# Linear attention and routed experts, followed by a second attention layer

A Trainium2 kernel in raw Bass, and a series of changes to it. Each change is traced through the code, then its result is given.

`first_layer` walks units of two 128-row tiles through a software pipeline in which every engine runs its own `step(n, i, r)` and all but sync handle several units at different lags. Operands are kept as a rounded half and a remainder, and `mm3` adds three products of these halves on the tensor engine; the scalar engine rounds and applies activations, the vector and Pool engines form the remainders, and the sync queue loads. `sums` accumulates normalized inputs against keys in `m_ps` over one batch row of `ROW` units; when `row_closed` fires, at step ROW + 1 for row 0, the sums are split into `m2`, `kv` multiplies them by the value weights, and the product is split into `kv2` for `values`. In the pipeline, hand-overs between engines rest on semaphore waits whose counts follow from the unit, chunk or row number. `experts` and `second_layer` then run in the same style.

## The inputs

The reference program's inputs, by name, type and shape:

~~~text
L0_attn_x: float32 [8, 1024, 256]
L0_attn_W: float32 [256, 768]
L0_ffn_gate_w: float32 [8, 256]
L0_ffn_wg: float32 [8, 256, 64]
L0_ffn_wu: float32 [8, 256, 64]
L0_ffn_wd: float32 [8, 64, 256]
L1_attn_W_qkv: float32 [256, 768]
L1_attn_W_out: float32 [256, 256]
L1_attn_b_out: float32 [256]
L1_ffn_attn_mask: bool [1024, 1024]
L1_ffn_Wg: float32 [256, 16]
L1_ffn_Wq: float32 [16, 256, 64]
L1_ffn_bq: float32 [16, 64]
L1_ffn_Wkv: float32 [16, 256, 128]
L1_ffn_bkv: float32 [16, 128]
L1_ffn_Wo: float32 [16, 64, 256]
L1_ffn_bo: float32 [256]
L1_ffn_ln_g: float32 [256]
L1_ffn_ln_b: float32 [256]
~~~

## The kernel

This version passes the check below. Parts that the changes do not touch are left out, as marked.

~~~python
from contextlib import ExitStack
import concourse.bass as bass
from concourse import mybir
F32 = mybir.dt.float32
F32R = mybir.dt.float32r
BF16 = mybir.dt.bfloat16
I32 = mybir.dt.int32
U32 = mybir.dt.uint32
ALU = mybir.AluOpType
ACT = mybir.ActivationFunctionType
AX_X = mybir.AxisListType.X
P = 128
CT = 4
CHUNK = CT * P
CPB = 2
LN_EPS = 1e-5
Z_EPS = 1e-6
MASKED = 3.0e38
class Names:
    pass
def program(nc, x, W, gate_w, wg, wu, wd, W_qkv, W_out, b_out, ln_g, ln_b, out):
    z = Names()
# ... lines 23 to 33 left out
    z.sorted_dram = nc.dram_tensor("sorted_rows", (z.E * z.REGION, z.D), F32)
    z.expert_dram = nc.dram_tensor("expert_rows", (z.SLOTS * P, z.D), F32)
    with ExitStack() as whole:
        def sb(name, shape, dt=F32):
            return whole.enter_context(nc.sbuf_tensor(name, shape, dt))
# ... lines 39 to 68 left out
def scope(nc, ctx):
    def sb(name, shape, dt=F32):
        return ctx.enter_context(nc.sbuf_tensor(name, shape, dt))
    def ps(name, shape):
        return ctx.enter_context(nc.psum_tensor(name, shape, F32))
    def sems(names):
        return {n: ctx.enter_context(nc.semaphore(n)) for n in names.split()}
    return sb, ps, sems
def pipeline(eng, first, step, last, units, slots):
# ... lines 78 to 82 left out
    for n in range(units - slots, last + 1):
        step(n, n % slots, n // slots)
def mm3(nc, out, lhs, rhs, first, last, **kw):
    nc.tensor.matmul(out, lhs[0], rhs[0], start=first, stop=False, **kw)
    nc.tensor.matmul(out, lhs[0], rhs[1], start=False, stop=False, **kw)
    return nc.tensor.matmul(out, lhs[1], rhs[0], start=False, stop=last, **kw)
def first_layer(nc, z, W, gate_w, wg, wu, wd):
    KD, D, E, NK, NV = z.KD, z.D, z.E, z.NK, z.NV
    UT = 2
    UNITS = z.TILES // UT
    ROW = z.L // (UT * P)
    SLOTS = 2 * ROW
    CU = CT // UT
    X_SLOTS, TWO = 4, 2
    V_LAG = ROW + 2
    COUNT_LAG = CU + 1
    SCATTER_LAG = COUNT_LAG + 1
    assert UNITS % SLOTS == 0 and CU == 2 and UT * D <= 512 and NK + (CT + 1) * E <= 512
    with ExitStack() as ctx:
# ... lines 102 to 148 left out
        t_ps = ps("t1_ps", [P, KD, UT * P])
        q_ps = ps("q1_ps", [P, KD, UT * P])
        k_ps = ps("k1_ps", [P, UT, 512])
        m_ps = ps("m1_ps", [P, KD, D])
        ks_ps = ps("ks1_ps", [P, 512])
        v_ps = ps("v1_ps", [P, UT, 512])
        count_ps = k_ps[:, 0, NK:NK + (CT + 1) * E]
        g = sems("w_loaded gate_loaded moe_w_loaded blank consts gate_turned rounded split step zeroed zeros_stored "
                 "stats_done halves_met diff_squared var_found var_ready rstd_ready shift_ready xn_ready xn_rounded "
                 "xn_split t_ready t_rounded t_split k_ready k_exp k_capped k_full k_read k_rounded k_split k_added q_ready q_exp "
                 "q_capped q_full q_rounded q_split best_found ties_found ties_ranked lead_found picked counted "
                 "row_based row_masked row_found row_ready row_kept base_moved sums_done m_rounded m_split kv_ready "
                 "kv_rounded kv_split v_ready zsum_ready zinv_ready rows_ready")
        x_loaded = [ctx.enter_context(nc.semaphore(f"xa_loaded{i}")) for i in range(X_SLOTS)]
        scattered = [ctx.enter_context(nc.semaphore(f"scattered{i}")) for i in range(SLOTS)]
        block = ctx.enter_context(nc.Block())
        x_units = z.x.rearrange("b (n u p) d -> (b n) p u d", u=UT, p=P)
        def there(n, least=0):
            return not isinstance(n, int) or least <= n < UNITS
        at = lambda i, ahead: (i + ahead) % SLOTS
        def chunk_counted(n, i, r):
# ... lines 170 to 172 left out
            return None
        def row_closed(n, i, r):
            if (i - 1) % ROW == 0 and there(n - ROW - 1):
                return r * TWO + (i - 1) // ROW - 1, ((i - 1) // ROW - 1) % TWO
            return None
        run = lambda eng, first, step, last: pipeline(eng, first, step, last, UNITS, SLOTS)
        FREE = UNITS + 2 - V_LAG
# ... lines 180 to 185 left out
        SPLITS = len(weights)
        @block.sync
        def _(sp):
            def step(n, i, r):
                m = n + 5
                if there(m):
                    if there(m, X_SLOTS):
                        sp.wait_ge(g["xn_ready"], m - X_SLOTS + 1)
                    sp.dma_start(xa[:, at(i, 5) % X_SLOTS], x_units[m]).then_inc(x_loaded[at(i, 5) % X_SLOTS], 16)
                if isinstance(m, int) and m == 1:
                    sp.dma_start(w_s[:], W.rearrange("(k p) n -> p k n", p=P)).then_inc(g["w_loaded"], 16)
                    sp.dma_start(gate_s, gate_w).then_inc(g["gate_loaded"], 16)
                if isinstance(m, int) and m == 4:
                    for k in range(KD):
                        for half, src in ((0, wg), (1, wu)):
                            sp.dma_start(z.wgu[:, k, :, half * z.DE:(half + 1) * z.DE],
                                         src[:, k * P:(k + 1) * P, :].rearrange("e p d -> p e d")).then_inc(g["moe_w_loaded"], 16)
                    for half in range(2):
                        sp.dma_start(z.wdn[half * z.DE:(half + 1) * z.DE], wd.rearrange("e d h -> d e h")).then_inc(g["moe_w_loaded"], 16)
                    sp.wait_ge(g["zeroed"], 1)
                    for e in range(E):
                        sp.dma_start(z.sorted_dram.ap()[e * z.REGION:e * z.REGION + P, :], zeros).then_inc(g["zeros_stored"], 16)
# ... lines 208 to 211 left out
        def _(pe):
            def turn(n, i):
                if there(n):
                    pe.wait_ge(g["xn_ready"], n + 1)
                    if there(n, 1):
                        pe.wait_ge(g["t_split"], n)
                    for k in range(KD):
                        for t in range(UT):
                            m = nc.tensor.transpose(t_ps[:, k, t * P:(t + 1) * P], xn[:, i, t, k * P:(k + 1) * P], z.ident[:])
                    m.then_inc(g["t_ready"], 1)
            def q(n, i, r):
                if there(n):
                    pe.wait_ge(g["t_split"], n + 1)
                    if there(n, 1):
                        pe.wait_ge(g["q_full"], n)
                    closed = row_closed(n - 1, (i - 1) % SLOTS, r if i else r - 1)
                    if closed:
                        pe.wait_ge(g["kv_split"], closed[0] + 1)
                    for j in range(KD):
                        for k in range(KD):
                            m = mm3(nc, q_ps[:, j, :], [z.wq[:, a, k, j * P:(j + 1) * P] for a in range(2)],
                                    [xt2[:, i % TWO, a, k, :] for a in range(2)], j == 0 and k == 0, k == KD - 1, skip_group_check=True)
                    m.then_inc(g["q_ready"], 1)
            def keys(n, i, r):
                if there(n):
                    if there(n, 1):
                        pe.wait_ge(g["k_read"], n)
                    before = chunk_counted(n - 1, (i - 1) % SLOTS, r if i else r - 1)
                    if before:
                        pe.wait_ge(g["base_moved"], before[0] + 1)
                    for t in range(UT):
                        for k in range(KD):
                            m = mm3(nc, k_ps[:, t, 0:NK], [xt2[:, i % TWO, a, k, t * P:(t + 1) * P] for a in range(2)],
                                    [z.wkg[:, a, k, :] for a in range(2)], k == 0, k == KD - 1, skip_group_check=True)
                        if t == 0:
                            count(n, i, r)
                    m.then_inc(g["k_ready"], 1)
            def count(n, i, r):
                counted = chunk_counted(n, i, r)
# ... lines 251 to 259 left out
                        m = nc.tensor.matmul(count_ps[:, CT * E:], z.ones_b[:], pick[:, s, t, :], start=False,
                                             stop=(t == CT - 1), skip_group_check=True)
                    m.then_inc(g["counted"], 1)
            def sums(n, i, r):
                if there(n):
                    pe.wait_ge(g["xn_split"], n + 1)
                    pe.wait_ge(g["k_split"], n + 1)
                    first, last = i % ROW == 0, i % ROW == ROW - 1
                    if first and there(n, 1):
                        pe.wait_ge(g["m_split"], (r * TWO + i // ROW) * 2)
                    for t in range(UT):
                        st, en = first and t == 0, last and t == UT - 1
                        kk = [k2[:, i % TWO, a, t, :] for a in range(2)]
                        for j in range(KD):
                            m = mm3(nc, m_ps[:, j, :], [xn2[:, i % TWO, a, t, j * P:(j + 1) * P] for a in range(2)], kk,
                                    st and j == 0, en, skip_group_check=True)
                    if last:
                        pe.wait_ge(g["k_added"], 2 * n + 2)
                        for j in range(KD):
                            m = nc.tensor.matmul(ks_ps[:, 2 * j:2 * j + 2], k_sum[:, i // ROW, j * P:(j + 1) * P], z.ones[:],
                                                 start=j == 0, stop=True, skip_group_check=True)
                    m.then_inc(g["sums_done"], 1)
            def kv(n, i, r):
                closed = row_closed(n, i, r)
                if closed:
                    b, _ = closed
                    pe.wait_ge(g["m_split"], 2 * b + 2)
                    if there(n):
                        pe.wait_ge(g["q_full"], n + 1)
                    for j in range(KD):
                        for k in range(KD):
                            m = mm3(nc, q_ps[:, j, :], [m2[:, a, k, j * P:(j + 1) * P] for a in range(2)],
                                    [z.wv[:, a, k, :] for a in range(2)], j == 0 and k == 0, k == KD - 1, skip_group_check=True)
                    m.then_inc(g["kv_ready"], 1)
            def values(n, i, r):
                if there(n):
                    if i % ROW == 0:
                        pe.wait_ge(g["kv_split"], r * TWO + i // ROW + 1)
                    pe.wait_ge(g["q_split"], n + 1)
                    if by_turns(n) and n > FREE:
                        if n == FREE + 1:
                            pe.wait_ge(g["k_read"], UNITS)
                            pe.wait_ge(g["base_moved"], UNITS // CU)
                        pe.wait_ge(g["rows_ready"], UT * (n - 1))
                    elif there(n, 1):
                        pe.wait_ge(g["rows_ready"], UT * n)
                    for t in range(UT):
                        for j in range(KD):
                            m = mm3(nc, v_bank(n)[:, t, 0:NV], [qt2[:, i, a, j, t * P:(t + 1) * P] for a in range(2)],
                                    [kv2[:, i // ROW, a, j, :] for a in range(2)], j == 0, j == KD - 1)
                    m.then_inc(g["v_ready"], 1)
            def step(n, i, r):
                turn(n + 1, at(i, 1))
                if isinstance(n, int) and n == 0:
                    pe.wait_ge(g["split"], SPLITS + 6)
                q(n, i, r)
                keys(n, i, r)
                if not there(n):
                    count(n, i, r)
                sums(n - 1, at(i, -1), r if i else r - 1)
                kv(n, i, r)
                values(n - V_LAG, at(i, -V_LAG), r if i >= V_LAG else r - 1)
            pe.wait_ge(g["consts"], 6)
            pe.wait_ge(g["gate_loaded"], 16)
            for k in range(KD):
                t = nc.tensor.transpose(gate_ps[:, k], gate_s[:, k * P:(k + 1) * P], z.ident[0:E, 0:E])
            t.then_inc(g["gate_turned"], 1)
            run(pe, -1, step, UNITS - 1 + V_LAG)
        @block.scalar
        def _(act):
            def norm_apply(n, i):
                if there(n):
                    act.wait_ge(g["shift_ready"], n + 1)
                    if there(n, SLOTS):
                        act.wait_ge(scattered[i], (n - i) * (16 * UT // SLOTS))
                    for t in range(UT):
                        m = nc.scalar.activation(xn[:, i, t, :], xa[:, i % X_SLOTS, t, :], ACT.Identity,
                                                 bias=shift[:, i % X_SLOTS, t:t + 1], scale=rstd[:, i % X_SLOTS, t:t + 1])
                    m.then_inc(g["xn_ready"], 1)
            def round_xn(n, i):
                if there(n):
                    act.wait_ge(g["xn_ready"], n + 1)
                    if there(n, TWO):
                        act.wait_ge(g["sums_done"], n - TWO + 1)
                    nc.scalar.activation(xn2[:, i % TWO, 0], xn[:, i], ACT.Copy).then_inc(g["xn_rounded"], 1)
            def round_turned(n, i):
                if there(n):
                    act.wait_ge(g["t_ready"], n + 1)
                    nc.scalar.activation(xt2[:, i % TWO, 0], t_ps[:], ACT.Copy).then_inc(g["t_rounded"], 1)
            def exp_q(n, i):
                if there(n):
                    act.wait_ge(g["q_ready"], n + 1)
                    if there(n, TWO):
                        act.wait_ge(g["q_split"], n - TWO + 1)
                    nc.scalar.activation(qf[:, i % TWO], q_ps[:], ACT.Exp).then_inc(g["q_exp"], 1)
            def exp_keys(n, i):
                if there(n):
                    act.wait_ge(g["k_ready"], n + 1)
                    if there(n, TWO):
                        act.wait_ge(g["k_split"], n - TWO + 1)
                    nc.scalar.activation(kf[:, i % TWO], k_ps[:, :, 0:D], ACT.Exp).then_inc(g["k_exp"], 1)
            def round_q(n, i):
                if there(n):
                    act.wait_ge(g["q_full"], n + 1)
                    nc.scalar.activation(qt2[:, i, 0], qf[:, i % TWO], ACT.Copy).then_inc(g["q_rounded"], 1)
            def round_keys(n, i):
                if there(n):
                    act.wait_ge(g["k_full"], n + 1)
                    if there(n, TWO):
                        act.wait_ge(g["sums_done"], n - TWO + 1)
                    nc.scalar.activation(k2[:, i % TWO, 0], kf[:, i % TWO], ACT.Copy).then_inc(g["k_rounded"], 1)
            def round_sums(n, i, r):
                closed = row_closed(n, i, r)
                if closed:
                    act.wait_ge(g["sums_done"], n - 1)
                    nc.scalar.activation(m2[:, 0], m_ps[:], ACT.Copy).then_inc(g["m_rounded"], 1)
                    nc.scalar.activation(kv2[:, closed[1], 0, :, D:NV], ks_ps[:, 0:2 * KD].rearrange("p (j c) -> p j c", c=2),
                                         ACT.Copy).then_inc(g["m_rounded"], 1)
            def round_kv(n, i, r):
                closed = row_closed(n, i, r)
                if closed:
                    act.wait_ge(g["kv_ready"], closed[0] + 1)
                    nc.scalar.activation(kv2[:, closed[1], 0, :, 0:D], q_ps[:], ACT.Copy).then_inc(g["kv_rounded"], 1)
            def scale_rows(n, i):
                if there(n):
                    act.wait_ge(g["zinv_ready"], n + 1)
                    if isinstance(n, int) and n == UNITS - 1:
                        act.wait_ge(g["zeros_stored"], 16 * E)
                    for t in range(UT):
                        nc.scalar.activation(z.res[:, bass.ds(UT * n + t, 1), :], v_bank(n)[:, t, 0:D].unsqueeze(1), ACT.Copy,
                                             scale=zinv[:, i, t:t + 1]).then_inc(g["rows_ready"], 1)
            def step(n, i, r):
                round_sums(n, i, r)
                round_turned(n + 1, at(i, 1))
                scale_rows(n - V_LAG - 1, at(i, -V_LAG - 1))
                exp_q(n, i)
                norm_apply(n + 2, at(i, 2))
                exp_keys(n, i)
                round_q(n, i)
                round_xn(n, i)
                round_keys(n, i)
                round_kv(n, i, r)
            act.wait_ge(g["w_loaded"], 16)
            for dst, src in weights:
                if src is gate_ps:
                    act.wait_ge(g["gate_turned"], 1)
                nc.scalar.activation(dst[:, 0], src, ACT.Copy).then_inc(g["rounded"], 1)
            run(act, -2, step, UNITS + V_LAG)
        @block.vector
        def _(dve):
            def norm_stats(n, i):
# ... lines 411 to 415 left out
            def meet_halves(n, i):
                if there(n):
                    s = i % X_SLOTS
                    dve.wait_ge(g["stats_done"], UT * n + UT)
                    nc.vector.tensor_tensor(pair[:, s], stats[:, s, :, 1:3], stats[:, s, :, 4:6], ALU.add).then_inc(g["halves_met"], 1)
                    nc.vector.tensor_tensor(diff[:, s], stats[:, s, :, 1], stats[:, s, :, 4], ALU.subtract).then_inc(g["halves_met"], 1)
            def square_difference(n, i):
                if there(n):
                    s = i % X_SLOTS
                    dve.wait_ge(g["halves_met"], 2 * n + 2)
                    nc.vector.scalar_tensor_tensor(diff_sq[:, s], diff[:, s], 0.25, diff[:, s], ALU.mult, ALU.mult).then_inc(g["diff_squared"], 1)
                    nc.vector.tensor_scalar(neg_mean[:, s], pair[:, s, :, 0], -0.5, None, ALU.mult)
            def variance(n, i):
                if there(n):
                    s = i % X_SLOTS
                    dve.wait_ge(g["diff_squared"], n + 1)
                    nc.vector.scalar_tensor_tensor(var[:, s], pair[:, s, :, 1], 1.0 / D, diff_sq[:, s], ALU.mult, ALU.add).then_inc(g["var_found"], 1)
            def variance_eps(n, i):
                if there(n):
                    s = i % X_SLOTS
                    dve.wait_ge(g["var_found"], n + 1)
                    nc.vector.tensor_scalar(var_eps[:, s], var[:, s], LN_EPS, None, ALU.add).then_inc(g["var_ready"], 1)
            def split_turned(n, i):
                if there(n):
                    dve.wait_ge(g["t_rounded"], n + 1)
                    nc.vector.tensor_tensor(xt2[:, i % TWO, 1], t_ps[:], xt2[:, i % TWO, 0].bitcast(F32), ALU.subtract).then_inc(g["t_split"], 1)
            def cap_q(n, i):
                if there(n):
                    f = qf[:, i % TWO]
                    dve.wait_ge(g["q_exp"], n + 1)
                    nc.vector.tensor_scalar(f, f, 1.0, None, ALU.min).then_inc(g["q_capped"], 1)
            def fill_q(n, i):
                if there(n):
                    f = qf[:, i % TWO]
                    dve.wait_ge(g["q_capped"], n + 1)
                    nc.vector.scalar_tensor_tensor(f, q_ps[:], 0.0, f, ALU.max, ALU.add).then_inc(g["q_full"], 1)
            def cap_keys(n, i):
                if there(n):
                    f = kf[:, i % TWO]
                    dve.wait_ge(g["k_exp"], n + 1)
                    nc.vector.tensor_scalar(f, f, 1.0, None, ALU.min).then_inc(g["k_capped"], 1)
            def fill_keys(n, i):
                if there(n):
                    f = kf[:, i % TWO]
                    dve.wait_ge(g["k_capped"], n + 1)
                    nc.vector.scalar_tensor_tensor(f, k_ps[:, :, 0:D], 0.0, f, ALU.max, ALU.add).then_inc(g["k_full"], 1)
                    nc.vector.tensor_copy(logit[:, i // CU % TWO, i % CU * UT:i % CU * UT + UT, :], k_ps[:, :, D:NK]).then_inc(g["k_read"], 1)
            def add_keys(n, i, t):
                if there(n):
                    rows = k_sum[:, i // ROW]
                    if t == 0:
                        dve.wait_ge(g["k_full"], n + 1)
                    if i % ROW == 0:
                        if t == 0:
                            if there(n, SLOTS):
                                dve.wait_ge(g["sums_done"], n - ROW)
                            nc.vector.tensor_tensor(rows, kf[:, i % TWO, 0], kf[:, i % TWO, 1], ALU.add).then_inc(g["k_added"], 2)
                    else:
                        dve.wait_ge(g["k_added"], 2 * n + t)
                        nc.vector.tensor_tensor(rows, rows, kf[:, i % TWO, t], ALU.add).then_inc(g["k_added"], 1)
            def split_keys(n, i):
                if there(n):
                    dve.wait_ge(g["k_rounded"], n + 1)
                    nc.vector.tensor_tensor(k2[:, i % TWO, 1], kf[:, i % TWO], k2[:, i % TWO, 0].bitcast(F32), ALU.subtract).then_inc(g["k_split"], 1)
            def route_and_place(n, i, r):
                routed = (r * (SLOTS // CU) + i // CU + 1, i // CU % TWO) if there(n) and i % CU == CU - 1 else None
                counted = chunk_counted(n, i, r)
                if counted:
                    c, s = counted
                    dve.wait_ge(g["counted"], c + 1)
                    if not (isinstance(c, int) and c == 0):
                        dve.wait_ge(g["base_moved"], c)
                    nc.vector.tensor_tensor(row[:, s], count_ps[:, 0:CT * E].rearrange("p (t e) -> p t e", e=E),
                                            z.next_row[:].unsqueeze(1).to_broadcast([P, CT, E]), ALU.add).then_inc(g["row_based"], 1)
                if routed:
                    rc, rs = routed
                    dve.wait_ge(g["k_read"], n + 1)
                    nc.vector.tensor_reduce(best[:, rs], logit[:, rs], AX_X, ALU.max).then_inc(g["best_found"], 1)
                if counted:
                    dve.wait_ge(g["row_based"], c + 1)
                    nc.vector.tensor_tensor(z.next_row[:], count_ps[:, CT * E:], z.next_row[:], ALU.add).then_inc(g["base_moved"], 1)
                    nc.vector.tensor_tensor(row[:, s], row[:, s], pick[:, s], ALU.mult).then_inc(g["row_masked"], 1)
                if routed:
                    dve.wait_ge(g["best_found"], rc)
                    nc.vector.tensor_tensor(tied[:, rs], logit[:, rs], best[:, rs].unsqueeze(2).to_broadcast([P, CT, E]), ALU.is_equal).then_inc(g["ties_found"], 1)
                if counted:
                    dve.wait_ge(g["row_masked"], c + 1)
                    nc.vector.tensor_reduce(row_f[:, s], row[:, s], AX_X, ALU.add).then_inc(g["row_found"], 1)
                if routed:
                    dve.wait_ge(g["ties_found"], rc)
                    nc.vector.tensor_tensor(tied[:, rs], tied[:, rs], z.first_rank[:], ALU.mult).then_inc(g["ties_ranked"], 1)
                if counted:
                    dve.wait_ge(g["row_found"], c + 1)
                    nc.vector.tensor_copy(row_u[:, (i - COUNT_LAG) // CU % (SLOTS // CU)], row_f[:, s]).then_inc(g["row_ready"], 1)
                if routed:
                    dve.wait_ge(g["ties_ranked"], rc)
                    nc.vector.tensor_reduce(lead[:, rs], tied[:, rs], AX_X, ALU.max).then_inc(g["lead_found"], 1)
                if counted:
                    nc.vector.tensor_copy(z.place[:, bass.ds(CT * c, CT)], row_f[:, s]).then_inc(g["row_kept"], 1)
                if routed:
                    dve.wait_ge(g["lead_found"], rc)
                    nc.vector.tensor_tensor(pick[:, rs], tied[:, rs], lead[:, rs].unsqueeze(2).to_broadcast([P, CT, E]), ALU.is_equal).then_inc(g["picked"], 1)
            def keep_pick(n, i, r):
                if there(n) and i % CU == CU - 1:
                    rc = r * (SLOTS // CU) + i // CU + 1
                    dve.wait_ge(g["picked"], rc)
                    nc.vector.tensor_copy(z.chosen[:, bass.ds(CT * rc - CT, CT), :], pick[:, i // CU % TWO])
            def split_sums(n, i, r):
                closed = row_closed(n, i, r)
                if closed:
                    b, s = closed
                    dve.wait_ge(g["m_rounded"], 2 * b + 2)
                    nc.vector.tensor_tensor(m2[:, 1], m_ps[:], m2[:, 0].bitcast(F32), ALU.subtract).then_inc(g["m_split"], 1)
                    nc.vector.tensor_tensor(kv2[:, s, 1, :, D:NV], ks_ps[:, 0:2 * KD].rearrange("p (j c) -> p j c", c=2),
                                            kv2[:, s, 0, :, D:NV].bitcast(F32), ALU.subtract).then_inc(g["m_split"], 1)
            def split_kv(n, i, r):
                closed = row_closed(n, i, r)
                if closed:
                    b, s = closed
                    dve.wait_ge(g["kv_rounded"], b + 1)
                    nc.vector.tensor_tensor(kv2[:, s, 1, :, 0:D], q_ps[:], kv2[:, s, 0, :, 0:D].bitcast(F32), ALU.subtract).then_inc(g["kv_split"], 1)
            def base_divisors(n, i):
                if there(n):
                    dve.wait_ge(g["v_ready"], n + 1)
                    nc.vector.tensor_scalar(zsum[:, i], v_bank(n)[:, :, D], Z_EPS, 2.0, ALU.add, ALU.mult).then_inc(g["zsum_ready"], 1)
            def invert_divisors(n, i):
                if there(n):
                    dve.wait_ge(g["zsum_ready"], n + 1)
                    nc.vector.reciprocal(zinv[:, i], zsum[:, i]).then_inc(g["zinv_ready"], 1)
            def split_weights():
                for k, (dst, src) in enumerate(weights):
                    dve.wait_ge(g["rounded"], k + 1)
                    nc.vector.tensor_tensor(dst[:, 1], src, dst[:, 0].bitcast(F32), ALU.subtract).then_inc(g["split"], 1)
                dve.wait_ge(g["consts"], 6)
                for dst, src in ((z.ones, ones_s[:, 0:2]), (z.ones_b, ones_s), (z.before, tri_s), (z.causal, causal_s),
# ... lines 551 to 563 left out
            def table_experts():
                dve.wait_ge(g["base_moved"], UNITS // CU)
                link(nc.vector.tensor_tensor(held[:], z.next_row[:], z.region0[:], ALU.subtract))
                link(nc.vector.tensor_scalar(held[:], held[:], float(P - 1), None, ALU.add))
                link(nc.vector.tensor_copy(held_i[:], held[:]))
                link(nc.vector.tensor_scalar(tiles_i[:], held_i[:], P.bit_length() - 1, None, ALU.arith_shift_right))
                link(nc.vector.tensor_copy(tiles[:], tiles_i[:]))
                link(nc.vector.memset(one_col[:], 1.0))
                link(nc.vector.tensor_tensor_scan(ends[:], one_col[:], tiles[:], 0.0, ALU.mult, ALU.add))
                link(nc.vector.scalar_tensor_tensor(z.moved[:], ends[:], float(-P), z.next_row[:], ALU.mult, ALU.add))
# ... lines 574 to 590 left out
            def step(n, i, r):
                late, ahead = (n - V_LAG - 1, at(i, -V_LAG - 1)), (n + 3, at(i, 3))
                if isinstance(n, int) and n == -1:
                    split_weights()
                base_divisors(*late)
                add_keys(n - 1, at(i, -1), 0)
                split_keys(n - 1, at(i, -1))
                add_keys(n - 1, at(i, -1), 1)
                invert_divisors(*late)
                split_sums(n, i, r)
                split_turned(n + 1, at(i, 1))
                norm_stats(*ahead)
                cap_q(n, i)
                meet_halves(*ahead)
                fill_q(n, i)
                square_difference(*ahead)
                cap_keys(n, i)
                variance(*ahead)
                fill_keys(n, i)
                variance_eps(*ahead)
                route_and_place(n, i, r)
                if isinstance(n, int) and n == UNITS + 1:
                    table_experts()
                split_kv(n, i, r)
                keep_pick(n, i, r)
                if isinstance(n, int) and n in tables:
                    tables[n]()
            run(dve, -3, step, UNITS + V_LAG)
            dve.wait_ge(g["row_kept"], UNITS // CU)
        @block.gpsimd
        def _(pool):
            def norm_scale(n, i):
                if there(n):
# ... lines 624 to 628 left out
            def split_xn(n, i):
                if there(n):
                    pool.wait_ge(g["xn_rounded"], n + 1)
                    s = i % TWO
                    nc.gpsimd.tensor_tensor(xn2[:, s, 1], xn[:, i], xn2[:, s, 0].bitcast(F32), ALU.subtract).then_inc(g["xn_split"], 1)
            def split_q(n, i):
                if there(n):
                    pool.wait_ge(g["q_rounded"], n + 1)
                    nc.gpsimd.tensor_tensor(qt2[:, i, 1], qf[:, i % TWO], qt2[:, i, 0].bitcast(F32), ALU.subtract).then_inc(g["q_split"], 1)
            def placed(n, i, r):
                if there(n):
                    pool.wait_ge(g["row_ready"], r * (SLOTS // CU) + i // CU + 1)
            def scatter(n, i):
                if there(n):
                    for t in range(UT):
                        k = i % CU * UT + t
                        nc.gpsimd.indirect_dma_start(
                            out=z.sorted_dram.ap(), out_offset=bass.IndirectOffsetOnAxis(ap=row_u[:, i // CU, k:k + 1], axis=0),
                            in_=xn[:, i, t, :], in_offset=None).then_inc(scattered[i], 16)
            def step(n, i, r):
                norm_scale(n + 2, at(i, 2))
                placed(n - SCATTER_LAG, at(i, -SCATTER_LAG), r if i >= SCATTER_LAG else r - 1)
                split_q(n - 1, at(i, -1))
                scatter(n - SCATTER_LAG, at(i, -SCATTER_LAG))
                split_xn(n, i)
# ... lines 654 to 676 left out
def experts(nc, z, W_qkv, W_out, b_out, ln_g, ln_b):
    KD, D, E, DE, SLOTS = z.KD, z.D, z.E, z.DE, z.SLOTS
    QUAD = 4
    PAIRS = SLOTS // 2
    ROUNDS = PAIRS // QUAD
    assert PAIRS == ROUNDS * QUAD
    with ExitStack() as ctx:
# ... lines 684 to 700 left out
        loaded = [[ctx.enter_context(nc.semaphore(f"loaded{u}_{i}")) for i in range(QUAD)] for u in range(2)]
        stored = [ctx.enter_context(nc.semaphore(f"stored{i}")) for i in range(QUAD)]
# ... lines 703 to 707 left out
        def load_again(eng, n, i, u):
            eng.wait_ge(g["t_ready"], n + i - QUAD + 1)
            load(eng, n + i, i, u)
        def load_first(eng, u):
# ... lines 712 to 747 left out
        def _(pe):
            def turn(n, i, reused):
# ... lines 750 to 753 left out
                for k in range(KD):
                    for u in range(2):
                        t = nc.tensor.transpose(t_ps[:, i % 2, k, u, :], xg[:, i, u, k * P:(k + 1) * P], z.ident[:])
                t.then_inc(g["t_ready"], 1)
            def gate_up(n, i, e, reused):
                pe.wait_ge(g["t_copied"], n + 1)
# ... lines 760 to 834 left out
        def _(act):
            def copy_turned(n, i, reused):
                act.wait_ge(g["t_ready"], n + 1)
                if reused:
                    act.wait_ge(g["gu_ready"], n - QUAD + 1)
                nc.scalar.activation(xgt[:, i], t_ps[:, i % 2], ACT.Copy).then_inc(g["t_copied"], 1)
            def relu(n, i):
                act.wait_ge(g["gu_ready"], n + 1)
                o = gu_ps[:, i % 2, 0:4 * DE].rearrange("p (u f) -> p u f", u=2)
                nc.scalar.activation(gate[:, i % 2], o[:, :, 0:DE], ACT.Relu).then_inc(g["gate_relu"], 1)
            def copy_hidden(n, i):
                act.wait_ge(g["ht_ready"], n + 1)
                nc.scalar.activation(hidt[:, i % 2], ht_ps[:, i % 2, 0:2 * P].rearrange("p (u t) -> p u t", u=2), ACT.Copy).then_inc(g["ht_rounded"], 1)
            def tanh(n, i):
                act.wait_ge(g["y_ready"], n + 1)
                nc.scalar.activation(th[:, i % 2], y_ps[:, i % 2], ACT.Tanh, scale=0.5).then_inc(g["y_tanh"], 1)
            def four_pairs(n, first, last):
                def turns(i):
# ... lines 853 to 879 left out
        def _(dve):
# ... lines 881 to 888 left out
            def hidden_rest(n, i):
                dve.wait_ge(g["ht_rounded"], n + 1)
                nc.vector.tensor_tensor(hidt[DE:P, i % 2], ht_ps[DE:P, i % 2, 0:2 * P].rearrange("p (u t) -> p u t", u=2),
                                        hidt[DE:P, i % 2], ALU.subtract).then_inc(g["ht_copied"], 1)
            def silu(n, i, reused):
                dve.wait_ge(g["y_tanh"], n + 1)
# ... lines 895 to 916 left out
            dve.wait_ge(g["wdn_rounded"], 1)
            nc.vector.tensor_tensor(wdn2[:, 1], z.wdn[:], wdn2[:, 0], ALU.subtract).then_inc(g["wdn_split"], 1)
            four_pairs(0, first=True)
            nc.vector.tensor_tensor(shift_all[:], z.chosen[:], z.moved[:].unsqueeze(1).to_broadcast([P, z.TILES, E]), ALU.mult).then_inc(g["shifts_ready"], 1)
            dve.wait_ge(g["shifts_ready"], 1)
            nc.vector.tensor_reduce(shift[:], shift_all[:], AX_X, ALU.add).then_inc(g["shift_found"], 1)
            dve.wait_ge(g["shift_found"], 1)
            nc.vector.tensor_tensor(z.place[:, 0:z.TILES], z.place[:, 0:z.TILES], shift[:], ALU.subtract).then_inc(g["shift_found"], 1)
            dve.wait_ge(g["shift_found"], 2)
            four_pairs(QUAD, second=True)
# ... lines 927 to 929 left out
def second_layer(nc, z):
    B, KD, D = z.B, z.KD, z.D
    SCALE = float(D) ** -0.5
    assert D == 4 ** (D.bit_length() // 2)
    UT = 2
    UNITS = z.TILES // UT
    SLOTS = 4
    assert UNITS % SLOTS == 0 and UT * D <= 512
    with ExitStack() as ctx:
# ... lines 939 to 982 left out
        per_slot = lambda name: [ctx.enter_context(nc.semaphore(f"{name}{i}")) for i in range(SLOTS)]
# ... lines 984 to 988 left out
        def there(n, least=0):
            return not isinstance(n, int) or least <= n < UNITS
# ... lines 991 to 1004 left out
            def step(n, i, _):
                load(n + 4, i)
                store(n - 2, at(i, -2))
# ... lines 1008 to 1011 left out
        def _(pe):
            def q(n, i):
                if there(n):
# ... lines 1015 to 1017 left out
                    for j in range(KD):
                        for k in range(KD):
                            m = nc.tensor.matmul(q_ps[:, j, :], wqk[:, k, j * P:(j + 1) * P], xt[:, i % 2, k, :],
                                                 start=(j == 0 and k == 0), stop=(k == KD - 1), skip_group_check=True)
                    m.then_inc(g["q_ready"], 1)
            def turn(n, i):
                if there(n):
# ... lines 1025 to 1027 left out
                    for k in range(KD):
                        for t in range(UT):
                            m = nc.tensor.transpose(t_ps[:, k, t * P:(t + 1) * P], xn[:, i, t, k * P:(k + 1) * P], z.ident[:])
                    m.then_inc(g["t_ready"], 1)
            def v(n, i):
                if there(n):
# ... lines 1034 to 1067 left out
            def step(n, i, _):
                q(n, i)
                turn(n + 1, at(i, 1))
                v(n, i)
                turn_probs(n - 1, at(i, -1))
                scores(n, i)
                attend(n - 1, at(i, -1))
# ... lines 1075 to 1089 left out
        def _(act):
            def copy_q(n, i):
                if there(n):
                    act.wait_ge(g["q_ready"], n + 1)
                    nc.scalar.activation(qt[:, i % 2], q_ps[:], ACT.Copy).then_inc(g["q_copied"], 1)
            def copy_turned(n, i):
                if there(n):
                    act.wait_ge(g["t_ready"], n + 1)
                    if there(n, 2):
                        act.wait_ge(g["s_ready"], n - 1)
                    nc.scalar.activation(xt[:, i % 2], t_ps[:], ACT.Copy).then_inc(g["t_copied"], 1)
            def copy_probs(n, i):
                if there(n):
                    act.wait_ge(g["pt_ready"], n + 1)
                    if there(n, 2):
                        act.wait_ge(g["att_ready"], n - 1)
                    nc.scalar.activation(prt[:, i % 2], pt_ps[:, 0:UT], ACT.Copy).then_inc(g["pt_copied"], 1)
            def copy_v(n, i):
                if there(n):
                    act.wait_ge(g["v_ready"], n + 1)
                    if there(n, 2):
                        act.wait_ge(g["att_ready"], n - 1)
                    nc.scalar.activation(vo[:, i % 2], v_ps[:], ACT.Copy).then_inc(g["v_copied"], 1)
            def norm_apply(n, i):
                if there(n):
                    act.wait_ge(g["shift_ready"], n + 1)
                    if there(n, SLOTS):
                        act.wait_ge(g["z_scaled"], n - SLOTS + 1)
                    for t in range(UT):
                        m = nc.scalar.activation(xn[:, i, t, :].unsqueeze(1), z.res[:, bass.ds(UT * n + t, 1), :], ACT.Identity,
                                                 bias=shift[:, i, t:t + 1], scale=rstd[:, i, 0, t:t + 1])
                    m.then_inc(g["xn_ready"], 1)
# ... lines 1122 to 1131 left out
            def step(n, i, _):
                copy_q(n, i)
                exp(n - 1, at(i, -1))
                copy_turned(n + 1, at(i, 1))
                copy_probs(n - 1, at(i, -1))
                copy_v(n, i)
                norm_apply(n + 2, at(i, 2))
                tanh(n, i)
            for f, o in enumerate((t_ps, q_ps, v_ps, a_ps)):
                act.wait_ge(g["turned_ready"], f + 1)
                nc.scalar.activation(turned[:, f], o[:], ACT.Copy).then_inc(g["turned_copied"], 1)
            for f, (dst, o) in enumerate(((wqk, t_ps), (wvo, v_ps))):
                act.wait_ge(g["folded_ready"], f + 1)
                nc.scalar.activation(dst[:], o[:], ACT.Copy, scale=-SCALE if dst is wqk else 1.0).then_inc(g["folded_copied"], 1)
            run(act, -2, step, UNITS)
        @block.vector
        def _(dve):
# ... lines 1149 to 1154 left out
            def scale_rows(n, i):
                if there(n):
                    dve.wait_ge(moe_loaded[i], turns(n, i, 16 * UT) + 16 * UT)
                    nc.vector.tensor_tensor(moe[:, i], moe[:, i], tiles(n), ALU.mult).then_inc(g["moe_scaled"], 1)
# ... lines 1159 to 1170 left out
            def meet_halves(n, i):
                if there(n):
                    dve.wait_ge(g["stats_done"], UT * n + UT)
                    nc.vector.tensor_tensor(pair[:, i], stats[:, i, :, 1:3], stats[:, i, :, 4:6], ALU.add).then_inc(g["halves_met"], 1)
                    nc.vector.tensor_tensor(diff[:, i], stats[:, i, :, 1], stats[:, i, :, 4], ALU.subtract).then_inc(g["halves_met"], 1)
            def square_difference(n, i):
                if there(n):
                    dve.wait_ge(g["halves_met"], 2 * n + 2)
                    nc.vector.scalar_tensor_tensor(diff_sq[:, i], diff[:, i], 0.25, diff[:, i], ALU.mult, ALU.mult).then_inc(g["diff_squared"], 1)
            def variance(n, i):
                if there(n):
                    dve.wait_ge(g["diff_squared"], n + 1)
                    nc.vector.scalar_tensor_tensor(var[:, i], pair[:, i, :, 1], 1.0 / D, diff_sq[:, i], ALU.mult, ALU.add).then_inc(g["var_found"], 1)
            def variance_eps(n, i):
                if there(n):
                    dve.wait_ge(g["var_found"], n + 1)
                    nc.vector.tensor_scalar(var_eps[:, i, 0], var[:, i], LN_EPS, None, ALU.add).then_inc(g["eps_added"], 1)
            def inverse_variance(n, i):
                if there(n):
# ... lines 1190 to 1285 left out
            def step(n, i, _):
                gather(n + 4, i)
                norm_scale(n + 2, at(i, 2))
                shift_gate(n, i)
                indexed(n + 5, at(i, 5))
                result(n - 2, at(i, -2))
            indexed(0, 0)
            run(pool, -4, step, UNITS + 1)
_INS = ["L0_attn_x", "L0_attn_W", "L0_ffn_gate_w", "L0_ffn_wg", "L0_ffn_wu", "L0_ffn_wd", "L1_attn_W_qkv", "L1_attn_W_out",
        "L1_attn_b_out", "L1_ffn_ln_g", "L1_ffn_ln_b"]
def kernel(**inputs):
# ... lines 1297 to 1301 left out
    for name in _INS:
        a = np.ascontiguousarray(inputs[name])
        arrays[f"in_{name}"] = a
        args.append(nc.dram_tensor(f"in_{name}", a.shape, mybir.dt.from_np(a.dtype), kind="ExternalInput").ap())
    x = arrays["in_L0_attn_x"]
    out = nc.dram_tensor("out_rows", x.shape, mybir.dt.from_np(x.dtype), kind="ExternalOutput").ap()
# ... lines 1308 to 1311 left out
~~~

## The check

Each version is built for the chip and then run in the instruction-level simulator with its race detector on. The run must end, and the outputs must be finite and agree with the reference within bounds. A version can fail by a data race (a PSUM bank conflict among them), a semaphore race, a deadlock, NaN or inf, wrong values, a read of memory that it has not written, or a refusal by the build. The simulator fills memory that was never written with NaN and refuses most reads of bytes that still belong to an earlier tile.

## Change 1, to the kernel above

~~~diff
--- before.py
+++ after.py
@@ -266,7 +266,7 @@
                     pe.wait_ge(g["k_split"], n + 1)
                     first, last = i % ROW == 0, i % ROW == ROW - 1
                     if first and there(n, 1):
-                        pe.wait_ge(g["m_split"], (r * TWO + i // ROW) * 2)
+                        pe.wait_ge(g["kv_split"], r * TWO + i // ROW)
                     for t in range(UT):
                         st, en = first and t == 0, last and t == UT - 1
                         kk = [k2[:, i % TWO, a, t, :] for a in range(2)]
@@ -284,11 +284,9 @@
                 if closed:
                     b, _ = closed
                     pe.wait_ge(g["m_split"], 2 * b + 2)
-                    if there(n):
-                        pe.wait_ge(g["q_full"], n + 1)
                     for j in range(KD):
                         for k in range(KD):
-                            m = mm3(nc, q_ps[:, j, :], [m2[:, a, k, j * P:(j + 1) * P] for a in range(2)],
+                            m = mm3(nc, m_ps[:, j, :], [m2[:, a, k, j * P:(j + 1) * P] for a in range(2)],
                                     [z.wv[:, a, k, :] for a in range(2)], j == 0 and k == 0, k == KD - 1, skip_group_check=True)
                     m.then_inc(g["kv_ready"], 1)
             def values(n, i, r):
@@ -316,9 +314,13 @@
                 keys(n, i, r)
                 if not there(n):
                     count(n, i, r)
-                sums(n - 1, at(i, -1), r if i else r - 1)
                 kv(n, i, r)
+                before = lambda: sums(n - 1, at(i, -1), r if i else r - 1)
+                if not row_closed(n, i, r):
+                    before()
                 values(n - V_LAG, at(i, -V_LAG), r if i >= V_LAG else r - 1)
+                if row_closed(n, i, r):
+                    before()
             pe.wait_ge(g["consts"], 6)
             pe.wait_ge(g["gate_loaded"], 16)
             for k in range(KD):
@@ -379,7 +381,7 @@
                 closed = row_closed(n, i, r)
                 if closed:
                     act.wait_ge(g["kv_ready"], closed[0] + 1)
-                    nc.scalar.activation(kv2[:, closed[1], 0, :, 0:D], q_ps[:], ACT.Copy).then_inc(g["kv_rounded"], 1)
+                    nc.scalar.activation(kv2[:, closed[1], 0, :, 0:D], m_ps[:], ACT.Copy).then_inc(g["kv_rounded"], 1)
             def scale_rows(n, i):
                 if there(n):
                     act.wait_ge(g["zinv_ready"], n + 1)
@@ -394,11 +396,11 @@
                 scale_rows(n - V_LAG - 1, at(i, -V_LAG - 1))
                 exp_q(n, i)
                 norm_apply(n + 2, at(i, 2))
+                round_kv(n, i, r)
                 exp_keys(n, i)
                 round_q(n, i)
                 round_xn(n, i)
                 round_keys(n, i)
-                round_kv(n, i, r)
             act.wait_ge(g["w_loaded"], 16)
             for dst, src in weights:
                 if src is gate_ps:
@@ -533,7 +535,7 @@
                 if closed:
                     b, s = closed
                     dve.wait_ge(g["kv_rounded"], b + 1)
-                    nc.vector.tensor_tensor(kv2[:, s, 1, :, 0:D], q_ps[:], kv2[:, s, 0, :, 0:D].bitcast(F32), ALU.subtract).then_inc(g["kv_split"], 1)
+                    nc.vector.tensor_tensor(kv2[:, s, 1, :, 0:D], m_ps[:], kv2[:, s, 0, :, 0:D].bitcast(F32), ALU.subtract).then_inc(g["kv_split"], 1)
             def base_divisors(n, i):
                 if there(n):
                     dve.wait_ge(g["v_ready"], n + 1)
@@ -603,6 +605,8 @@
                 cap_q(n, i)
                 meet_halves(*ahead)
                 fill_q(n, i)
+                if there(n):
+                    split_kv(n, i, r)
                 square_difference(*ahead)
                 cap_keys(n, i)
                 variance(*ahead)
@@ -611,7 +615,8 @@
                 route_and_place(n, i, r)
                 if isinstance(n, int) and n == UNITS + 1:
                     table_experts()
-                split_kv(n, i, r)
+                if not there(n):
+                    split_kv(n, i, r)
                 keep_pick(n, i, r)
                 if isinstance(n, int) and n in tables:
                     tables[n]()
~~~

The change computes the `kv` product in `m_ps` instead of `q_ps`, guards the next row's `sums` with `kv_split`, and reorders `kv`, `sums`, `round_kv` and `split_kv`. Two things are to be checked: whether every read of `m_ps` for one row finishes before `kv` or the next `sums` overwrites it, and whether the new order on the three queues lets each wait on `kv_ready`, `kv_rounded` and `kv_split` be met.

Row 0 closes at step ROW + 1. `kv` there waits for `m_split` at 2; `split_sums` raises it twice, after `m_rounded` has reached 2, so all reads of the row's sums have ended before `kv` writes `m_ps`. `round_kv` waits for `kv_ready` at 1, `split_kv` for `kv_rounded` at 1, and `sums` for unit ROW, the next writer, for `kv_split` at `r * TWO + i // ROW`, which is 0 + 1. Each writer thus stands behind the last reader; row b adds b to each of these counts, 2b for `m_split` and `m_rounded`.

In that step the tensor queue holds `turn`, `q`, `keys`, `kv` and `values` ahead of the waiting `sums`. Ahead of `round_kv`, `round_sums` wants `sums_done` at ROW, `round_turned` wants `t_ready` at ROW + 3 and `exp_q` wants `q_ready` at ROW + 2, all raised earlier on the tensor queue. `norm_apply` keeps its place behind `exp_q`. `split_kv` follows `fill_q`, whose input comes from `exp_q`. Nothing ahead of either wants `sums_done` at ROW + 1, so the three waits are met.

Verdict: it passes the check.

Result: the version passed the check.

## Change 2, to the kernel above

~~~diff
--- before.py
+++ after.py
@@ -533,7 +533,7 @@
                 if closed:
                     b, s = closed
                     dve.wait_ge(g["kv_rounded"], b + 1)
-                    nc.vector.tensor_tensor(kv2[:, s, 1, :, 0:D], q_ps[:], kv2[:, s, 0, :, 0:D].bitcast(F32), ALU.subtract).then_inc(g["kv_split"], 1)
+                    nc.vector.tensor_tensor(kv2[:, s, 1, :, 0:D], m_ps[:], kv2[:, s, 0, :, 0:D].bitcast(F32), ALU.subtract).then_inc(g["kv_split"], 1)
             def base_divisors(n, i):
                 if there(n):
                     dve.wait_ge(g["v_ready"], n + 1)
~~~

The change makes `split_kv` subtract the rounded half in `kv2` from `m_ps` rather than from `q_ps`. Two things are to be checked: whether `m_ps` holds the product that `round_kv` rounded into `kv2` when `split_kv` reads it, and whether the matmuls of `sums` that write `m_ps` are ordered against that read.

`kv` writes its product to `q_ps[:, j, :]`, and `round_kv` copies `q_ps[:]` into `kv2[:, closed[1], 0, :, 0:D]`. Row 0 closes at step ROW + 1. There the tensor queue runs `sums` for unit ROW ahead of `kv`; besides its operands, that call waits for `m_split` at 2, not for `kv_split`, and then restarts `m_ps`. When `split_kv` reads `m_ps`, it therefore finds the first unit of row 1, not the product.

The read is ordered. The Trainium skill's page "TensorE: Matmul & The Clock Gate" states that matmuls complete in program order, so `kv_ready` at 1 covers those `sums` matmuls, and `kv_rounded` passes this on to `split_kv`. The next `sums` follows `q` for unit ROW + 2, which waits for `kv_split` at 1.

So no race occurs, but the value is wrong. The second half becomes `m_ps` minus the rounded product, and `mm3` in `values` adds the queries times both halves. Up to the small term of the query remainder, the product cancels and foreign sums remain. In the last row no unit follows, and the row's own unmultiplied sums remain instead.

Verdict: it gives wrong values.

Result: the version gave wrong values.

~~~text
output 0 (8, 1024, 256): relative error 1.077e+00 (under 2e-2 is asked for); farthest at (4, 176, 96): -34.117984771728516 for 11162.4638671875
~~~

## Change 3, on top of change 1

~~~diff
--- before.py
+++ after.py
@@ -224,9 +224,6 @@
                     pe.wait_ge(g["t_split"], n + 1)
                     if there(n, 1):
                         pe.wait_ge(g["q_full"], n)
-                    closed = row_closed(n - 1, (i - 1) % SLOTS, r if i else r - 1)
-                    if closed:
-                        pe.wait_ge(g["kv_split"], closed[0] + 1)
                     for j in range(KD):
                         for k in range(KD):
                             m = mm3(nc, q_ps[:, j, :], [z.wq[:, a, k, j * P:(j + 1) * P] for a in range(2)],
@@ -395,9 +392,9 @@
                 round_turned(n + 1, at(i, 1))
                 scale_rows(n - V_LAG - 1, at(i, -V_LAG - 1))
                 exp_q(n, i)
-                norm_apply(n + 2, at(i, 2))
                 round_kv(n, i, r)
                 exp_keys(n, i)
+                norm_apply(n + 2, at(i, 2))
                 round_q(n, i)
                 round_xn(n, i)
                 round_keys(n, i)
~~~

The change removes the `kv_split` wait from `q` on the tensor engine and moves `norm_apply` behind `round_kv` and `exp_keys` on the scalar engine. Two things are to be checked: whether the remaining `q_full` wait covers every earlier reader of `q_ps`, and whether `round_kv` and `exp_keys` can complete without the `xn_ready` increment that `norm_apply` now issues after them.

In the version it starts from, `kv` writes `m_ps`, and `round_kv` and `split_kv` read `m_ps`, so of `q` and `kv` only `q` still writes `q_ps`. Its readers for unit n - 1 are `exp_q` and `fill_q`. `cap_q` waits for `q_exp`, `fill_q` for `q_capped`, and `fill_q` raises `q_full`. The remaining `pe.wait_ge(g["q_full"], n)` thus stands behind both reads. `m_ps` keeps its own guard: `sums` for unit ROW waits for `kv_split` at 1 at the end of tensor step ROW + 1.

In scalar step ROW + 1, `round_kv` wants `kv_ready` at 1 and `exp_keys` wants `k_ready` at ROW + 2, both from tensor step ROW + 1. That tensor step opens with `turn` for unit ROW + 2, which needs `xn_ready` at ROW + 3, raised by `norm_apply` in scalar step ROW. `kv` also needs `m_split` at 2, which follows from `round_sums` at the head of the scalar step. The moved `norm_apply` raises `xn_ready` to ROW + 4, which `turn` wants only in tensor step ROW + 2. Both calls can complete before it.

Verdict: it passes the check.

Result: the version passed the check.

## Change 4, on top of change 3

~~~diff
--- before.py
+++ after.py
@@ -392,12 +392,12 @@
                 round_turned(n + 1, at(i, 1))
                 scale_rows(n - V_LAG - 1, at(i, -V_LAG - 1))
                 exp_q(n, i)
-                round_kv(n, i, r)
+                norm_apply(n + 2, at(i, 2))
                 exp_keys(n, i)
-                norm_apply(n + 2, at(i, 2))
                 round_q(n, i)
                 round_xn(n, i)
                 round_keys(n, i)
+                round_kv(n, i, r)
             act.wait_ge(g["w_loaded"], 16)
             for dst, src in weights:
                 if src is gate_ps:
@@ -602,8 +602,6 @@
                 cap_q(n, i)
                 meet_halves(*ahead)
                 fill_q(n, i)
-                if there(n):
-                    split_kv(n, i, r)
                 square_difference(*ahead)
                 cap_keys(n, i)
                 variance(*ahead)
@@ -612,8 +610,7 @@
                 route_and_place(n, i, r)
                 if isinstance(n, int) and n == UNITS + 1:
                     table_experts()
-                if not there(n):
-                    split_kv(n, i, r)
+                split_kv(n, i, r)
                 keep_pick(n, i, r)
                 if isinstance(n, int) and n in tables:
                     tables[n]()
~~~

The change moves `round_kv` to the end of the scalar engine's `step`, puts `norm_apply` back ahead of `exp_keys`, and issues `split_kv` after `route_and_place` in every step. Two things are to be checked: whether `m_ps` keeps the `kv` product until the later `round_kv` and `split_kv` have read it, and whether nothing ahead of them in their queues depends on the `sums` that waits for `kv_split`.

For row 0, `sums` for unit ROW waits for `kv_split` at 1 before its first matmul into `m_ps`. Only `split_kv` raises that count, after `kv_rounded` at 1, and `round_kv` raises that one when its own read is done. The chain runs on counts, so issuing both calls later leaves the product in `m_ps` until both have read it.

At step ROW + 1 the tensor queue has `turn`, `q`, `keys`, `kv` and `values` ahead of the held `sums`. Ahead of `round_kv`, `exp_keys` wants `k_ready` at ROW + 2, `round_xn` and `round_keys` want `sums_done` at ROW, and `round_q` and `round_keys` want `q_full` and `k_full` at ROW + 2. The last two come from `fill_q` and `fill_keys`, which precede `split_kv` on the vector queue. Ahead of `split_kv`, `route_and_place` wants `counted`, raised by the `count` that `keys` calls before `kv`. The held `sums` would raise `sums_done` to ROW + 1, and no wait listed asks for that value, so both calls are reached.

Verdict: it passes the check.

Result: the version passed the check.

## Change 5, on top of change 3

~~~diff
--- before.py
+++ after.py
@@ -392,9 +392,9 @@
                 round_turned(n + 1, at(i, 1))
                 scale_rows(n - V_LAG - 1, at(i, -V_LAG - 1))
                 exp_q(n, i)
+                norm_apply(n + 2, at(i, 2))
                 round_kv(n, i, r)
                 exp_keys(n, i)
-                norm_apply(n + 2, at(i, 2))
                 round_q(n, i)
                 round_xn(n, i)
                 round_keys(n, i)
@@ -602,8 +602,6 @@
                 cap_q(n, i)
                 meet_halves(*ahead)
                 fill_q(n, i)
-                if there(n):
-                    split_kv(n, i, r)
                 square_difference(*ahead)
                 cap_keys(n, i)
                 variance(*ahead)
@@ -612,8 +610,7 @@
                 route_and_place(n, i, r)
                 if isinstance(n, int) and n == UNITS + 1:
                     table_experts()
-                if not there(n):
-                    split_kv(n, i, r)
+                split_kv(n, i, r)
                 keep_pick(n, i, r)
                 if isinstance(n, int) and n in tables:
                     tables[n]()
~~~

The change puts `norm_apply` ahead of `round_kv` on the scalar engine and issues `split_kv` after `route_and_place` in every step on the vector engine. Two things are to be checked: whether `sums` leaves `m_ps` untouched until the later `split_kv` has read it, and whether the waits ahead of `split_kv` and `round_kv` can be met while the tensor engine holds `sums` for `kv_split`.

For row 0, `kv` writes `m_ps`, `round_kv` reads it on `kv_ready` at 1, and `split_kv` reads it on `kv_rounded` at 1 and raises `kv_split`. `sums` for unit ROW waits for `kv_split` at `r * TWO + i // ROW`, which is 1, ahead of its first matmul. However late `split_kv` is issued, that `sums` cannot touch `m_ps` before its read.

At step ROW + 1, `cap_keys` stands ahead of `split_kv` and wants `k_exp` at ROW + 2 from `exp_keys`, which stands behind `round_kv`. `round_kv` wants only `kv_ready`, raised ahead of the held `sums`; `kv` in turn needs `m_split` at 2 from `split_sums`, which precedes `cap_keys` on the vector queue. The two queues therefore do not close a circle.

`norm_apply` is fed by the `norm_scale` that opens Pool's step. The Pool step before it has, as its last printed call, `split_xn` for unit ROW, which wants `xn_rounded` at ROW + 1 from scalar step ROW. `route_and_place` wants `counted`, raised within `keys`. None of these depends on the held `sums`.

Verdict: it passes the check.

Result: the version passed the check.

## Change 6, on top of change 3

~~~diff
--- before.py
+++ after.py
@@ -281,9 +281,11 @@
                 if closed:
                     b, _ = closed
                     pe.wait_ge(g["m_split"], 2 * b + 2)
+                    if there(n):
+                        pe.wait_ge(g["q_full"], n + 1)
                     for j in range(KD):
                         for k in range(KD):
-                            m = mm3(nc, m_ps[:, j, :], [m2[:, a, k, j * P:(j + 1) * P] for a in range(2)],
+                            m = mm3(nc, q_ps[:, j, :], [m2[:, a, k, j * P:(j + 1) * P] for a in range(2)],
                                     [z.wv[:, a, k, :] for a in range(2)], j == 0 and k == 0, k == KD - 1, skip_group_check=True)
                     m.then_inc(g["kv_ready"], 1)
             def values(n, i, r):
@@ -392,9 +394,9 @@
                 round_turned(n + 1, at(i, 1))
                 scale_rows(n - V_LAG - 1, at(i, -V_LAG - 1))
                 exp_q(n, i)
+                norm_apply(n + 2, at(i, 2))
                 round_kv(n, i, r)
                 exp_keys(n, i)
-                norm_apply(n + 2, at(i, 2))
                 round_q(n, i)
                 round_xn(n, i)
                 round_keys(n, i)
~~~

The change makes `kv` write its product to `q_ps` after a wait on `q_full`, and puts `norm_apply` ahead of `round_kv` on the scalar engine. Two things are to be checked: whether `round_kv` and `split_kv` read the buffer that holds the `kv` product, and whether the next `q` is ordered correctly against the use of `q_ps` by `kv`.

`kv` now writes `q_ps[:, j, :]` and raises `kv_ready`. `round_kv` answers that count by copying `m_ps[:]` into `kv2[:, closed[1], 0, :, 0:D]`, and `split_kv` subtracts that half from `m_ps[:]`. When row 0 closes at step ROW + 1, `m_ps` holds the sums of units 0 to ROW - 1, because `sums` for unit ROW waits for `kv_split` at 1. Both halves of `kv2` thus describe the sums before the multiplication by `z.wv`, and no line reads the product.

For `q_ps`, `kv` waits for `q_full` at ROW + 2, which stands behind `exp_q` and `fill_q` of unit ROW + 1. `fill_q` precedes `split_kv` on the vector queue, so that wait is met. The next `q` follows `kv` on the tensor queue and restarts the buffer with `j == 0 and k == 0`; `exp_q` waits for its `q_ready`. The queries stay right and every access is ordered.

The fault is therefore in the data alone. In every row `values` multiplies the queries by unprojected sums, and the first layer's attention is wrong throughout.

Verdict: it gives wrong values.

Result: the version gave wrong values.

~~~text
output 0 (8, 1024, 256): relative error 1.077e+00 (under 2e-2 is asked for); farthest at (4, 176, 96): 20.137897491455078 for 11162.4638671875
~~~
